# A change to a kernel

A Trainium2 kernel in raw Bass. Each change is traced through the code before it is run; then its result is given, and at the end why.

## The inputs

The reference program's inputs, by name, type and shape:

~~~text
x: float32 [4, 512, 512]
fside_BxSx1_0: float32 [4, 512, 1]
cond_2048: float32 [4, 512]
L1_cond_W_emb: float32 [512, 1024]
L1_cond_b_emb: float32 [1024]
L1_cond_g_norm: float32 [512]
L1_cond_W_qkv: float32 [512, 1536]
L1_cond_g_q: float32 [32]
L1_cond_g_k: float32 [32]
L1_cond_W_out: float32 [512, 512]
L2_cond_W_ih: float32 [512, 1536]
L2_cond_W_hh: float32 [512, 1536]
L2_cond_b_ih: float32 [1536]
L2_cond_b_hh: float32 [1536]
~~~

## The kernel

This version passes the check below. Parts that the changes do not touch are left out, as marked.

~~~python
from contextlib import ExitStack
import itertools
import concourse.bass as bass
from concourse import mybir
from concourse.alu_op_type import AluOpType as ALU
FP32 = mybir.dt.float32
FP16 = mybir.dt.float16
INT32 = mybir.dt.int32
INT16 = mybir.dt.int16
UINT16 = mybir.dt.uint16
ACT = mybir.ActivationFunctionType
AX = mybir.AxisListType
P = 128
B, S, D = 4, 512, 512
NT = S // P
NC = D // P
TOPK = 5120
HEADS = 16
DH = D // HEADS
# ... lines 20 to 24 left out
N_VALUES = S * D
PER = NT * D
HIGH_BITS, LOW_BITS = 15, 16
VECTORS = (("cond", 0, B * NC), ("fside", 16, B * NT), ("b_emb", 32, 2 * NC), ("g_norm", 40, NC),
           ("b_ih", 44, 3 * NC), ("b_hh", 56, 3 * NC))
VEC_ROWS = 68
FIRST_HIGH = B
FIRST_ABOVE = FIRST_HIGH + B * HIGH_BITS
FIRST_LOW = FIRST_ABOVE + B
# ... lines 34 to 39 stand in the diff
STARTS = [sum(LENGTHS[:q]) for q in range(len(LENGTHS))]
CHUNKS = len(LENGTHS)
CHUNK_AT = [(q, ss) for q, length in enumerate(LENGTHS) for ss in range(length)]
HALF_ROW = D // 2
ROW_GROUPS = 2
# ... lines 45 to 51 stand in the diff
row_power row_root row_rms diagonals x_turned normed_turned x_cols x_normed
projected qk_square qk_rows head_power values head_root qk_normed keys_gained
stack_high stack_low stack_turned heads_act heads_dve
scores top neg_top exp probs_turned probs_act probs_dve pv inv_weight inv_spread inv_turned inv_cols out_cols
w_out plus_o plus_w_out
# ... lines 57 to 62 left out
def count_kind(n):
    if n < FIRST_HIGH:
# ... lines 65 to 116 left out
class Kernel:
# ... lines 118 to 121 left out
        self.sem = {n: ctx.enter_context(nc.semaphore(n)) for n in SEMAPHORES}
        self.psum = ctx.enter_context(nc.psum_tensor("psum", [P, 8, 512], FP32))
        self.banks = [self.psum[:, i] for i in range(8)]
# ... lines 125 to 129 left out
    def view(self, region, at_kib, dtype, *shape):
        n = 1
        for s in shape:
            n *= s
        words = n * {FP32: 4, INT32: 4, FP16: 2, INT16: 2, UINT16: 2}[dtype] // 4
        flat = self.regions[region][:, int(at_kib * 256):int(at_kib * 256) + words]
        if dtype is not FP32:
            flat = flat.bitcast(dtype)
        names = " ".join(f"d{i}" for i in range(len(shape)))
        sizes = {f"d{i}": s for i, s in enumerate(shape[1:], 1)}
        return flat.rearrange(f"p ({names}) -> p {names}", **sizes) if len(shape) > 1 else flat
    def small(self, name, *shape, dtype=FP32):
        return self.ctx.enter_context(self.nc.sbuf_tensor(name, [P, *shape], dtype))
    def bank(self, i, *shape, at=0):
        n = 1
        for s in shape:
            n *= s
        names = " ".join(f"d{j}" for j in range(len(shape)))
        sizes = {f"d{j}": s for j, s in enumerate(shape[1:], 1)}
        flat = self.banks[i][:, at:at + n]
        return flat.rearrange(f"p ({names}) -> p {names}", **sizes) if len(shape) > 1 else flat
    def layout(self):
        view, small = self.view, self.small
        self.ident = small("ident", P)
        self.ident16 = small("ident16", P, dtype=FP16)
# ... lines 155 to 160 stand in the diff
        self.cond_rows = view("cond", 0, FP32, B, D)
        self.vec_rows = view("scratch", 0, FP32, P)[0:VEC_ROWS]
        self.vec = small("vec", VEC_ROWS)
        vec = {name: self.vec[:, at:at + n] for name, at, n in VECTORS}
        self.condT = vec["cond"].rearrange("p (b k) -> p b k", k=NC)
        self.fside = vec["fside"].rearrange("p (b t) -> p b t", t=NT)
        self.b_emb = vec["b_emb"]
        self.g_norm = vec["g_norm"]
        self.g_q = small("g_q", DH)
        self.g_k = small("g_k", DH)
        self.b_ih = vec["b_ih"].rearrange("p (g k) -> p g k", k=NC)
        self.b_hh = vec["b_hh"].rearrange("p (g k) -> p g k", k=NC)
        self.w_emb = view("cols", 0, FP32, NC, 2 * D)
        self.w_qkv = view("w_a", 0, FP32, NC, GATES * D)
        self.w_out = view("w_out", 0, FP32, NC, D)
        self.most = small("most", 2)
        self.absmax = small("absmax", 2)
# ... lines 178 to 182 left out
        self.hh = [small(f"hh_{x}", 1) for x in ("absmax", "power", "scale", "unscale")]
# ... lines 184 to 188 left out
        self.logit_scale = small("logit_scale", 1)
        self.minus_logit_scale = small("minus_logit_scale", 1)
# ... lines 191 to 196 stand in the diff
        self.v = view("work", 0, FP32, B, NT, D)
        self.flat = [self.v[:, b].rearrange("p t d -> p (t d)") for b in range(B)]
        self.neg_max, self.total = small("neg_max", B, NT), small("total", B, NT)
        self.row_scale = small("row_scale", B, NT)
        self.keys = view("w_b", 0, INT16, B, PER)
        self.lows = view("w_b", 0, UINT16, B, PER)
        self.halves = [f.bitcast(INT16).rearrange("p (n two) -> p n two", two=2) for f in self.flat]
        self.uhalves = [f.bitcast(UINT16).rearrange("p (n two) -> p n two", two=2) for f in self.flat]
        self.masks = [view("cols", 16 + 4 * b, FP16, PER // P, P) for b in range(B)]
# ... lines 206 to 216 left out
        self.pivot = small("pivot", B)
        self.neg_pivot = small("neg_pivot", B)
        self.eq = view("w_hh", 20, FP16, NT, D)
        self.prefix = view("w_hh", 12, FP32, NT, D)
        self.n_eq = small("n_eq", B, NT)
        self.n_gt = small("n_gt", B)
        self.gt_sign = small("gt_sign", B)
        self.side = [view(*place, FP16, NT, D) for place in (("scratch", 0), ("w_hh", 0), ("w_hh", 4), ("w_hh", 8))]
        self.earlier = small("earlier", B, NT)
        self.quota = small("quota", B, NT)
        self.row_eq = small("row_eq", B)
        self.squares = view("cols", 30, FP32, D)
# ... lines 229 to 235 stand in the diff
                          for place in (("cond", 0), ("rows", 0), ("rows", 8), ("rows", 16))]
        self.probs = [view("rows", 8 * b, FP32, 4, S) for b in range(B)]
        self.probT = view("work", 0, FP32, HPG, NT, S)
        self.xnT = view("work", 16, FP32, NC, S)
        self.qT = view("scratch", 0, FP16, HEADS, S)
        self.kT = view("w_b", 0, FP16, HEADS, S)
        self.values = view("w_b", 16, FP32, NT, D)
        self.oT = view("cond", 0, FP32, NC, S)
# ... lines 244 to 249 left out
        self.place = view("cond", 0, FP32, B, D)
# ... lines 251 to 262 left out
        self.rows_out = view("w_b", 0, FP32, 4, D)
        self.both = small("both", GATES, NC)
    def slots(self, i):
        return self.bank(i, COPIES, 2, B, 4)
R_BANK, Z_BANK, N_BANK, SIDE_BANK = (0, 3), (1, 4), (2, 5), (6, 7)
# ... lines 268 to 276 stand in the diff
    e.dma_start(k.w_out, k.d_w_out.rearrange("(k p) n -> p k n", p=P)).then_inc(s["w_out_in"], 16)
    e.wait_ge(s["masked"], NT * B)
    for c in range(NC):
        e.dma_start(k.w_hh_raw[:, c], k.d_w_hh[c * P:(c + 1) * P]).then_inc(s["w_hh_in"], 16)
    e.wait_ge(s["projected"], 3 * NT * B)
    e.dma_start(k.w_ih, k.d_w_ih.rearrange("(k p) n -> p k n", p=P)).then_inc(s["w_ih_in"], 16)
    e.wait_ge(s["plus_w_out"], NC * B)
    e.wait_ge(s["w_out"], NC * B)
    e.wait_ge(s["scores"], 2 * len(UNITS) * B)
    e.wait_ge(s["pv"], 2 * NC * B)
    e.dma_start(k.place.rearrange("p b d -> p (b d)"),
                k.d_cond.rearrange("b d -> (b d)").partition_broadcast(P)).then_inc(s["grid_in"], 16)
# ... lines 289 to 299 left out
def pool_program(e, k):
    s = k.sem
    e.memset(k.ident[:], 0.0).then_inc(s["const"], 1)
    e.memset(k.ident16[:], 0.0).then_inc(s["const"], 1)
    e.memset(k.ones[:], 1.0).then_inc(s["const"], 1)
    e.memset(k.ones16[:], 1.0).then_inc(s["const"], 1)
    e.memset(k.zero[:], 0.0).then_inc(s["const"], 1)
    e.wait_ge(s["const"], 5)
    for m in (k.ident, k.ident16):
        e.affine_select(out=m[:], in_=m[:], compare_op=ALU.not_equal, fill=1.0, base=0, pattern=[[-1, P]],
                        channel_multiplier=1).then_inc(s["const"], 1)
# ... lines 311 to 324 stand in the diff
            e.partition_all_reduce(k.hh[0][:], k.hh_chunk_most[:, NC:], P, bass.bass_isa.ReduceOp.max).then_inc(s["absmax"], 1)
        for t in range(NT):
            pool_keys(e, k, b, t)
            if t == 0 and b + 1 < B:
                pool_mask(e, k, b + 1)
# ... lines 330 to 334 left out
        for g in range(NC):
# ... lines 336 to 340 left out
            if b:
                e.wait_ge(s["w_out"], NC * b)
# ... lines 343 to 348 left out
def pool_mask(e, k, b):
    s = k.sem
    for t in range(NT):
        e.wait_ge(s["taken"], 4 * b + t + 1)
        e.wait_ge(s["prefix"], 2 * (4 * b + t) + 1)
        e.tensor_tensor(k.x[:, b, t], k.x[:, b, t], k.eq[:, t], ALU.add).then_inc(s["masked"], 1)
# ... lines 355 to 383 left out
    for half in range(2):
# ... lines 385 to 388 left out
    for half in range(2):
# ... lines 390 to 392 left out
        for half in range(2):
# ... lines 394 to 413 left out
def act_program(e, k):
    s = k.sem
    rows = {"cond": k.d_cond.rearrange("b (k p) -> (b k) p", p=P), "fside": k.d_fside.rearrange("b (t p) o -> (b t) (p o)", p=P),
            "b_emb": k.d_b_emb.rearrange("(k p) -> k p", p=P), "g_norm": k.d_g_norm.rearrange("(k p) -> k p", p=P),
            "b_ih": k.d_b_ih.rearrange("(k p) -> k p", p=P), "b_hh": k.d_b_hh.rearrange("(k p) -> k p", p=P)}
    for name, at, n in VECTORS:
        e.dma_start(k.vec_rows[at:at + n], rows[name]).then_inc(s["side_in"], 16)
    e.dma_start(k.g_q[:], k.d_g_q.partition_broadcast(P)).then_inc(s["small_in"], 16)
    e.dma_start(k.g_k[:], k.d_g_k.partition_broadcast(P)).then_inc(s["small_in"], 16)
    e.wait_ge(s["vec"], 1)
    e.activation(k.vec[:], k.bank(7, VEC_ROWS), ACT.Copy).then_inc(s["vec"], 1)
    for b in range(B):
        e.wait_ge(s["row_max"], b + 1)
        for t in range(NT):
            e.activation(k.v[:, b, t], k.x[:, b, t], ACT.Exp, bias=k.neg_max[:, b, t:t + 1],
# ... lines 429 to 440 stand in the diff
    act_columns(e, k, 0)
    logit_scale = act_register(e, "act_logit_scale", k.logit_scale)
    for b in range(B):
        act_attention(e, k, b, logit_scale)
    act_gru(e, k)
    for i, b in enumerate((0, 2)):
# ... lines 447 to 456 stand in the diff
        b = n % B
        e.wait_ge(s["mask_summed"], n + 1)
        e.activation(k.counts[:, b:b + 1], k.bank(b, 2)[:, 0:1], ACT.Copy).then_inc(s["sum_copied"], 1)
# ... lines 460 to 462 left out
    act_bound(e, k, COUNTS - 1)
def act_way(e, k, n):
# ... lines 465 to 473 left out
    if kind == "above":
        e.activation(k.low_shift[:, col], count, ACT.Identity, bias=k.shift[:, col]).then_inc(s["signed"], 1)
# ... lines 476 to 502 left out
def act_row_roots(e, k, b):
    s = k.sem
    e.wait_ge(s["row_rms"], 2 * b + 1)
    e.activation(k.row_rms[:, b], k.row_rms[:, b], ACT.Sqrt).then_inc(s["row_root"], 1)
def act_columns(e, k, b):
    s = k.sem
    if b == 0:
        e.wait_ge(s["prepared"], 15)
    else:
        e.wait_ge(s["pv"], 2 * NC * b)
    for c in range(NC):
        e.wait_ge(s["normed_turned"], NC * b + c + 1)
        e.activation(k.xnT[:, c], k.bank(2 + c % 2, S), ACT.Identity, scale=k.col_scale[:, c, b:b + 1],
                     bias=k.col_shift[:, c, b:b + 1]).then_inc(s["x_normed"], 1)
def act_take_projected(e, k, b, t):
    s = k.sem
    n = NT * b + t
    if n:
# ... lines 521 to 527 stand in the diff
    e.activation(k.head_power[:, t], k.head_power[:, t], ACT.Sqrt).then_inc(s["head_root"], 1)
def act_stack(e, k, b, t, i):
# ... lines 530 to 532 left out
    src = k.qk[:, t, i * HEADS:(i + 1) * HEADS].unsqueeze(2).broadcast_to([P, HEADS, 2, DH])
# ... lines 534 to 537 left out
    e.activation(hi, src, ACT.Copy).then_inc(s["stack_high"], 1)
def act_turn_stack(e, k, b, t, i):
# ... lines 540 to 542 left out
    if t == i == 0:
        e.wait_ge(s["x_cols"], NC * (b + 1))
    e.activation((k.qT, k.kT)[i][:, 0:8, t * P:(t + 1) * P], to, ACT.Copy).then_inc(s["heads_act"], 1)
# ... lines 546 to 559 left out
def act_divide(e, k, b, g):
    s = k.sem
    e.wait_ge(s["inv_turned"], NC * b + g + 1)
    e.activation(k.oT[:, g], k.bank(7, S), ACT.Copy).then_inc(s["inv_cols"], 1)
def act_attention(e, k, b, logit_scale):
    s = k.sem
    act_take_projected(e, k, b, 0)
    for t in range(1, NT):
# ... lines 568 to 576 left out
        elif t == 1:
            act_row_powers(e, k, b + 1)
        elif t == 2:
            act_row_roots(e, k, b + 1)
# ... lines 581 to 586 stand in the diff
        act_exponentials(e, k, b, n, logit_scale)
    for n, (g, t, pair) in enumerate(UNITS):
        u = len(UNITS) * b + n
# ... lines 590 to 596 left out
        e.activation(k.probT[:, 2 * pair, :, t * P:(t + 1) * P], k.bank(4, NT, P), ACT.Copy).then_inc(s["probs_act"], 1)
        if n + AHEAD < len(UNITS):
# ... lines 599 to 606 left out
def act_put(e, k, st, half):
    s = k.sem
    h = "AB"[half]
    q, ss = CHUNK_AT[st]
# ... lines 611 to 626 left out
def act_take_rows(e, k, i, bank):
# ... lines 628 to 633 left out
    e.activation(k.rows_out[:, slot, part * HALF_ROW:(part + 1) * HALF_ROW], k.bank(bank, HALF_ROW), ACT.Copy).then_inc(s["rows_out"], 1)
def act_hat(e, k, i):
# ... lines 636 to 638 left out
    if second:
        e.wait_ge(s["hat"], 2 * n + 1)
        e.activation(k.sampling[:, b, c], k.away[:, n % 2], ACT.Relu, scale=-1.0, bias=k.ones[:, 0:1]).then_inc(s["hat"], 1)
    else:
        e.wait_ge(s["grid"], 2 * B + b + 1)
        if n > 1:
            e.wait_ge(s["hat"], 2 * n - 2)
# ... lines 646 to 651 stand in the diff
    scale = act_register(e, "act_scale", k.gate_scale)
    e.wait_ge(s["gru_first"], 3)
# ... lines 654 to 656 left out
    for half in range(2):
        act_put(e, k, 0, half)
    for st in range(S):
# ... lines 660 to 676 left out
def act_sigmoid_r(e, k, st, half, unscale):
# ... lines 678 to 680 left out
    e.activation(k.mix[half][:, :, :, 3], k.rz[half][:, 0], ACT.Sigmoid, scale=unscale).then_inc(s[f"rsig{h}"], 1)
def act_give(e, k, st, half, minus_unscale):
# ... lines 683 to 685 left out
    e.activation(k.give[half][:, :, :, 2], k.rz[half][:, 1], ACT.Sigmoid, scale=minus_unscale).then_inc(s[f"give{h}"], 1)
# ... lines 687 to 689 left out
    e.wait_ge(s[f"nline{h}"], st + 1)
    e.activation(k.line[half][:, :, :, 0], k.nline[half][:, :, :, 3], ACT.Tanh, scale=unscale).then_inc(s[f"tanh{h}"], 1)
# ... lines 692 to 698 stand in the diff
    dve_weights(e, k, 1)
    dve_row_max(e, k, 3)
# ... lines 701 to 704 left out
    dve_mask(e, k, 2)
    e.wait_ge(s["diagonal"], 4 * B)
# ... lines 707 to 719 stand in the diff
        dve_attention(e, k, b)
    dve_gru(e, k)
    for b in (1, 3):
        e.wait_ge(s["last_rows"], b + 1)
        e.wait_ge(s[f"out{b}"], 16 * (NT - 1))
        e.tensor_copy(k.rows_out[:, b], k.bank(b, D)).then_inc(s["last_taken_dve"], 1)
def dve_row_max(e, k, b):
    s = k.sem
    e.wait_ge(s[f"x_in{b}"], 16)
    e.tensor_reduce(k.neg_max[:, b], k.x[:, b], AX.X, ALU.max, negate=True).then_inc(s["row_max"], 1)
def dve_weights(e, k, b):
    s = k.sem
    e.wait_ge(s["exp_rows"], 4 * (b + 1))
    e.reciprocal(k.row_scale[:, b], k.total[:, b]).then_inc(s["weighted"], 1)
    e.wait_ge(s["weighted"], 6 * b + 1)
    e.scalar_tensor_tensor(k.row_scale[:, b], k.row_scale[:, b], float(S) ** -0.5, k.fside[:, b],
                           ALU.mult, ALU.mult).then_inc(s["weighted"], 1)
# ... lines 737 to 746 stand in the diff
    e.tensor_tensor(k.gain[:], k.g_q[:], k.g_k[:], ALU.mult).then_inc(done, 1)
    e.wait_ge(s["vec"], 2)
    e.tensor_reduce(k.most[:, 0:1], k.condT.rearrange("p b k -> p (b k)"), AX.X, ALU.max,
# ... lines 750 to 755 stand in the diff
    e.wait_ge(done, 5)
    e.tensor_scalar(k.power[:].bitcast(INT32), k.guarded[:].bitcast(INT32), 0x7F800000, None, ALU.bitwise_and).then_inc(done, 1)
    e.wait_ge(done, 6)
    e.reciprocal(k.inverse[:], k.power[:]).then_inc(done, 1)
    e.wait_ge(done, 7)
    e.tensor_scalar(k.h_unscale[:], k.power[:, 0:1], 2.0 ** -12, None, ALU.mult).then_inc(done, 1)
    e.tensor_scalar(k.h_scale[:], k.inverse[:, 0:1], 2.0 ** 12, None, ALU.mult).then_inc(done, 1)
    e.tensor_scalar(k.gain[:], k.gain[:], k.inverse[:, 1:2], None, ALU.mult).then_inc(done, 1)
    e.tensor_scalar(k.minus_logit_scale[:], k.power[:, 1:2], -float(DH) ** -0.5, None, ALU.mult).then_inc(done, 1)
    e.tensor_scalar(k.logit_scale[:], k.power[:, 1:2], float(DH) ** -0.5, None, ALU.mult).then_inc(done, 1)
    e.wait_ge(done, 12)
def dve_scales(e, k):
    s = k.sem
    done = s["prepared"]
    e.wait_ge(s["sums"], 1)
    e.tensor_tensor(k.emb[:], k.bank(7, 2 * NC, B), k.b_emb.unsqueeze(2).broadcast_to([P, 2 * NC, B]), ALU.add).then_inc(done, 1)
    e.wait_ge(done, 13)
    e.tensor_scalar(k.col_scale[:], k.emb[:, :NC], 1.0, None, ALU.add).then_inc(done, 1)
    e.wait_ge(done, 14)
    e.tensor_tensor(k.col_scale[:], k.col_scale[:], k.g_norm.unsqueeze(2).broadcast_to([P, NC, B]), ALU.mult).then_inc(done, 1)
# ... lines 776 to 788 left out
def dve_search(e, k):
    s = k.sem
    dve_rank(e, k)
    for n in range(FIRST_HIGH, COUNTS):
        dve_mask(e, k, n)
# ... lines 794 to 799 stand in the diff
    e.wait_ge(s["pivot"], 1)
    e.tensor_copy(uwhole[:, :, 0], k.low[:]).then_inc(s["pivot"], 1)
    e.wait_ge(s["pivot"], 3)
    e.tensor_scalar(k.neg_pivot[:], k.pivot[:], -1.0, None, ALU.mult).then_inc(s["pivot"], 1)
def dve_rank(e, k):
# ... lines 805 to 808 left out
    e.tensor_scalar(k.lack[:], clear, -1.0, float(TOPK - N_VALUES) - 0.5, ALU.mult, ALU.add).then_inc(s["ranked"], 1)
    e.tensor_scalar(k.over[:], clear, float(N_VALUES - 2 * TOPK + 1), None, ALU.add).then_inc(s["ranked"], 1)
    e.wait_ge(s["ranked"], 1)
    e.tensor_scalar(k.bound[:], k.enough[:], 2.0, -1.0, ALU.mult, ALU.add).then_inc(s["ranked"], 1)
# ... lines 813 to 815 left out
    e.tensor_tensor(k.shift[:], k.lack[:], k.over[:], ALU.add).then_inc(s["ranked"], 1)
def dve_mask(e, k, n):
# ... lines 818 to 828 left out
    elif kind == "above":
        e.wait_ge(s["bound"], bounds_before(n - B) + 1)
        e.tensor_scalar(k.above[:, col], k.bound[:, col], 0.5, 0.5, ALU.mult, ALU.add).then_inc(s["highs"], 1)
        e.tensor_scalar(k.high[:, col], k.bound[:, col], 0.5, -0.5, ALU.mult, ALU.add).then_inc(s["highs"], 1)
# ... lines 833 to 835 left out
        e.scalar_tensor_tensor(k.lows[:, b], k.keys[:, b], k.high[:, col], k.uhalves[b][:, :, 0],
                               ALU.is_equal, ALU.mult).then_inc(s["lows"], 1)
    elif i == 0:
# ... lines 839 to 847 left out
    e.scalar_tensor_tensor(k.w16[:, c, 0].rearrange("p a n -> p (a n)"), k.w_hh_raw[:, c], k.hh[2][:], k.w_kept[:, c],
                           ALU.mult, ALU.subtract).then_inc(s["w_low"], 1)
# ... lines 850 to 860 stand in the diff
        e.wait_ge(s["quota"], q + t - 1)
        e.tensor_tensor(k.earlier[:, b, t:t + 1], k.earlier[:, b, t - 1:t], k.n_eq[:, b, t - 1:t], ALU.add).then_inc(s["quota"], 1)
# ... lines 863 to 875 stand in the diff
def dve_mask_quota(e, k, b):
    s = k.sem
    e.wait_ge(s["places"], b + 1)
    e.tensor_scalar(k.quota[:, b], k.bank(6, B, NT)[:, b], -1.0, float(TOPK), ALU.mult, ALU.add).then_inc(s["quota"], 1)
def dve_mask_taken(e, k, b):
    s = k.sem
    e.wait_ge(s["quota"], 7 * b + 8)
    e.wait_ge(s["prefix"], 8 * (b + 1))
    for t in range(NT):
        e.scalar_tensor_tensor(k.eq[:, t], k.prefix[:, t], k.quota[:, b, t:t + 1], k.eq[:, t],
                               ALU.is_le, ALU.mult).then_inc(s["taken"], 1)
def dve_row_scales(e, k, b):
    s = k.sem
    e.wait_ge(s["row_power"], NT * (b + 1))
# ... lines 890 to 895 stand in the diff
    if b:
# ... lines 897 to 905 stand in the diff
        e.tensor_copy(k.xT[:, c, b], k.bank(c % 2, S)).then_inc(s["x_cols"], 1)
def dve_take_projected(e, k, b, t):
    s = k.sem
    n = NT * b + t
    e.wait_ge(s["qk_square"], 2 * n + 2)
# ... lines 911 to 922 stand in the diff
    e.wait_ge(s["head_power"], 3 * n + 3)
    e.wait_ge(s["qk_rows"], 2 * n + 2)
    e.tensor_tensor(k.qk[:, t], k.qk[:, t], k.head_power[:, t].unsqueeze(2).broadcast_to([P, QK, DH]),
# ... lines 926 to 950 left out
def dve_maxima(e, k, b, n):
    s = k.sem
    pair = UNITS[n][2]
    cols = unit_columns(n)
    u = len(UNITS) * b + n
    if n == 0 and b:
        e.wait_ge(s["exp"], 2 * u)
    e.wait_ge(s["scores"], 2 * u + 2)
    e.tensor_reduce(k.top[:, cols], k.psum[:, 2 * pair:2 * pair + 2], AX.X, ALU.max).then_inc(s["top"], 1)
    if b == B - 1:
        e.wait_ge(s["top"], u + 1)
        e.tensor_tensor(k.neg_top[:, cols], k.top[:, cols], k.minus_logit_scale[:].broadcast_to([P, 2]), ALU.mult).then_inc(s["neg_top"], 1)
# ... lines 963 to 968 left out
def dve_scale_of(e, k, tiles, name, reduced):
    s = k.sem
    absmax, power, scale, unscale = tiles
# ... lines 972 to 980 left out
def dve_attention(e, k, b):
# ... lines 982 to 990 left out
    for t in range(1, NT):
# ... lines 992 to 1001 left out
        elif t == 2:
# ... lines 1003 to 1005 left out
    dve_stack(e, k, b, NT - 1, 0)
# ... lines 1007 to 1019 stand in the diff
            dve_maxima(e, k, b, n + AHEAD)
# ... lines 1021 to 1023 left out
        if n % 8 == 0 and n:
            e.wait_ge(s["pv"], 2 * (NC * b + g - 1) + 1)
# ... lines 1026 to 1031 stand in the diff
            if spread:
                e.wait_ge(s["inv_spread"], spread)
# ... lines 1034 to 1039 left out
def dve_place(e, k, i):
    s = k.sem
    r, b = divmod(i, B)
    place = k.place[:, b]
# ... lines 1044 to 1047 left out
    if r == 0:
        e.tensor_scalar(place, place, 1.0, 0.5, ALU.add, ALU.mult).then_inc(s["grid"], 1)
    elif r == 1:
        e.tensor_scalar(place, place, float(D - 1), float(D - 1), ALU.mult, ALU.min).then_inc(s["grid"], 1)
    else:
        e.tensor_scalar(place, place, 0.0, None, ALU.max).then_inc(s["grid"], 1)
def dve_add_states(e, k, tile, b, c):
    s = k.sem
    rows = slice(tile * P, (tile + 1) * P)
# ... lines 1057 to 1061 left out
def dve_gru(e, k):
    s = k.sem
    done = s["gru_first"]
# ... lines 1065 to 1073 left out
    for bank in R_BANK + Z_BANK:
        e.memset(k.slots(bank)[:, 0, :, :, 2], 0.0).then_inc(done, 1)
    for half in range(2):
# ... lines 1077 to 1081 left out
    for half in range(2):
        first = k.state[:, 0, 2 * half:2 * half + 2]
# ... lines 1084 to 1126 left out
def dve_high(e, k, st, half, nxt):
# ... lines 1128 to 1133 left out
    e.tensor_tensor_scan(k.parts[nxt][half][:].rearrange("p c b q -> p (c b q)"), k.give[half][:].rearrange("p c b q -> p (c b q)"),
                         k.line[half][:].rearrange("p c b q -> p (c b q)"), 0.0, ALU.mult, ALU.add).then_inc(s[f"high{h}"], 1)
def dve_line(e, k, st, half):
# ... lines 1137 to 1141 left out
    e.tensor_tensor_scan(line, k.give[half][:].rearrange("p c b q -> p (c b q)"), line, 0.0,
                         ALU.mult, ALU.add).then_inc(s[f"line{h}"], 1)
# ... lines 1144 to 1150 left out
def pe_program(e, k):
    s = k.sem
# ... lines 1153 to 1160 stand in the diff
        pe_attention(e, k, b)
    pe_gru(e, k)
    tile = NT - 1
    rows = slice(tile * P, (tile + 1) * P)
    for b in range(B):
        e.wait_ge(s["x3"], NC * (B * tile + b + 1))
        for c in range(NC):
            made = e.matmul(k.bank(b, D), k.xT[:, c, b, rows], k.sampling[:, b, c], start=(c == 0), stop=(c == NC - 1))
# ... lines 1169 to 1181 stand in the diff
    s = k.sem
    b = n % B
    if cs[0] == 0:
# ... lines 1185 to 1187 left out
    for c in cs:
        made = e.matmul(k.bank(b, 2), k.masks[b][:, c], k.ones16[:, 0:2], start=(c == 0), stop=(c == PER // P - 1))
    if cs[-1] == PER // P - 1:
        made.then_inc(s["mask_summed"], 1)
# ... lines 1192 to 1197 stand in the diff
    e.matmul(k.bank(4 + b, 4)[:, 2:3], k.ones16[:], k.counts[:, b:b + 1], start=True, stop=True).then_inc(s["counted"], 1)
def pe_search(e, k):
    for n in range(COUNTS):
        pe_count(e, k, n, range(PAIRS_AHEAD))
        if n and n != FIRST_HIGH:
            pe_sum(e, k, n - 1)
        pe_count(e, k, n, range(PAIRS_AHEAD, PER // P))
        if n == FIRST_HIGH - 1:
            pe_sum(e, k, n)
    pe_sum(e, k, COUNTS - 1)
def pe_places(e, k, b):
# ... lines 1209 to 1213 left out
    elif b > 1:
        e.wait_ge(s["out_cols"], NC * (b - 1))
    e.matmul(places[:, b], k.before[:], k.n_eq[:, b], start=True, stop=False)
    e.wait_ge(s["quota"], 7 * b + 7)
    e.matmul(places[:, b], k.ones[:], k.earlier[:, b], start=False, stop=True).then_inc(s["places"], 1)
def pe_columns(e, k, b):
    s = k.sem
# ... lines 1221 to 1241 stand in the diff
    for i in outputs:
        bank = 3 * (t % 2) + i
        if t == 0:
            e.wait_ge(s["x_normed"], NC * (b + 1))
            e.wait_ge(s["x_cols"], NC * (b + 1))
            if b == 0 and i == 0:
                e.wait_ge(s["w_qkv_in"], 16)
        elif t == 1:
            if b and i:
                e.wait_ge(s[("probs_act", "probs_dve")[i - 1]], len(UNITS) * b)
        elif i < 2:
            e.wait_ge(s["qk_rows"], 2 * (n - 2) + i + 1)
        else:
            e.wait_ge(s["values"], n - 1)
        for c in range(NC):
            made = e.matmul(k.bank(bank, D), k.xnT[:, c, t * P:(t + 1) * P], k.w_qkv[:, c, i * D:(i + 1) * D],
                            start=(c == 0), stop=(c == NC - 1))
        made.then_inc(s["projected"], 1)
def pe_turn_stack(e, k, b, t, i):
# ... lines 1261 to 1264 left out
    for half in range(2):
        to = k.banks[6 + half][:].bitcast(FP16).rearrange("p (h n) -> p h n", h=8)
        if t == i == half == 0 and b + 1 < B:
            e.wait_ge(s["quota"], 7 * (b + 1) + 8)
        if t or i:
            e.wait_ge(s[("heads_act", "heads_dve")[half]], n)
        elif b:
            e.wait_ge(s[("out_cols", "inv_cols")[half]], NC * b)
# ... lines 1273 to 1285 stand in the diff
            elif m == 2:
                e.wait_ge(s["values"], n + 3)
            else:
# ... lines 1289 to 1297 stand in the diff
    u = len(UNITS) * b + n
    if n == 0:
        e.wait_ge(s["heads_act"], TURNS * (b + 1))
        e.wait_ge(s["heads_dve"], TURNS * (b + 1))
    for i in range(2):
        h = g * HPG + 2 * pair + i
        if n >= 2:
            e.wait_ge(s["exp"], 2 * (u - 2) + i + 1)
        elif b:
            e.wait_ge(s["plus_w_out"], NC * (b - 1) + 2 * pair + i + 1)
        elif n == 0:
            e.wait_ge(s["qk_rows"], 2 * NT)
            e.wait_ge(s["values"], NT)
        e.matmul(k.bank(2 * pair + i, S), k.qT[:, h, t * P:(t + 1) * P], k.kT[:, h], start=True, stop=True).then_inc(s["scores"], 1)
def pe_turn(e, k, b, n):
# ... lines 1313 to 1315 left out
    for i in range(2):
        slot, bank = 2 * pair + i, 4 + i
# ... lines 1318 to 1323 left out
        for kt in range(NT):
            made = e.transpose(k.bank(bank, NT, P)[:, kt], k.probs[b][:, slot, kt * P:(kt + 1) * P], k.ident[:])
        made.then_inc(s["probs_turned"], 1)
def pe_weighted_values(e, k, b, g, half, kt):
# ... lines 1328 to 1338 left out
    for i in range(HPG):
        h = g * HPG + i
        made = e.matmul(k.banks[6][DH * i:DH * i + DH, queries], k.values[:, kt, h * DH:(h + 1) * DH], k.probT[:, i, kt, queries],
                        start=(kt == 0), stop=(kt == NT - 1), tile_position=(0, DH * i))
    if kt == NT - 1:
        made.then_inc(s["pv"], 1)
def pe_divide(e, k, b, g):
# ... lines 1346 to 1352 left out
    for t in range(NT):
        made = e.matmul(k.bank(7, S)[:, t * P:(t + 1) * P], k.oT[:, g, t * P:(t + 1) * P], k.ident[:], start=True, stop=True)
    made.then_inc(s["inv_turned"], 1)
def pe_attention(e, k, b):
    pe_project(e, k, b, 0, (0, 1, 2))
    if b + 1 < B:
        pe_places(e, k, b + 1)
    for t in range(1, NT):
# ... lines 1361 to 1379 stand in the diff
        pe_turn(e, k, b, n)
        if n >= 4:
# ... lines 1382 to 1393 left out
def pe_gate_products(e, k, q, j, products, number):
# ... lines 1395 to 1402 left out
    for c in products:
        made = e.matmul(k.bank(SIDE_BANK[number % 2], B * LENGTHS[q]), k.w_ih[:, c, block * P:(block + 1) * P],
# ... lines 1405 to 1416 left out
def pe_row_products(e, k, i, products, number):
# ... lines 1418 to 1425 left out
    for c in products:
        made = e.matmul(k.bank(SIDE_BANK[number % 2], HALF_ROW), k.xT[:, c, b, tile * P:(tile + 1) * P], k.sampling[:, b, c, cols],
# ... lines 1428 to 1430 left out
def pe_gru(e, k):
# ... lines 1432 to 1436 left out
    for st in range(S):
        now = st % 2
        started, ready = set(), set()
        for u in GRU_UNITS:
# ... lines 1441 to 1451 left out
            first = (h, g) not in started
# ... lines 1453 to 1460 left out
            for ch in range(2):
                for c in range(2):
                    for part in range(2):
                        made = e.matmul(k.slots(bank)[:, :, ch, :, 0:2], k.w16[:, 2 * read + c, part, NC * "rzn".index(g) + 2 * half + ch],
# ... lines 1465 to 1499 left out
~~~

## The check

Each version is built for the chip and then run in the instruction-level simulator with its race detector on. The run must end, and the outputs must be finite and agree with the reference within bounds. A version can fail by a data race, a semaphore race, a deadlock, NaN or inf, wrong values, a read of memory that it has not written, or a refusal by the build. The simulator fills memory that was never written with NaN and refuses most reads of bytes that still belong to an earlier tile.

## Change 1, to the kernel above

~~~diff
--- before.py
+++ after.py
@@ -34,6 +34,12 @@
 COUNTS = FIRST_LOW + B * LOW_BITS
 UNITS = [(g, t, pair) for g in range(NC) for t in range(NT) for pair in range(2)]
 AHEAD = 2
+def values_in_turn(b, t):
+    return b > 0 or t < 2
+def projected_count(b, t, i):
+    if values_in_turn(b, t):
+        return 3 * (NT * b + t) + i + 1
+    return (9 + t if i == 2 else 2 * (t + 1) + i + 1)
 TURNS = 2 * NT
 LONG = 64
 LENGTHS = [32, 32] + [LONG] * ((S - 64) // LONG)
@@ -45,7 +51,7 @@
 COPIES = 5
 SEMAPHORES = """
 x_in0 x_in1 x_in2 x_in3 side_in cond_in small_in w_hh_in w_emb_in w_qkv_in w_out_in w_ih_in grid_in out0 out1 out2 out3
-const vec row_max weighted exp_rows diagonal keys_act keys_dve
+const vec emb_products emb_rows row_max weighted exp_rows diagonal keys_act keys_dve
 prepared sums absmax hh_most hh_scale w_high w_low w_kept
 mask_made mask_summed sum_copied counted ranked signed bound highs lows
 pivot gt_sign equal quota places prefix taken masked
@@ -155,6 +161,7 @@
         self.ones = small("ones", P)
         self.ones16 = small("ones16", P, dtype=FP16)
         self.zero = small("zero", 1)
+        self.warm = small("warm", B + 2)
         self.before = small("before", P)
         self.feature = small("feature", NC)
         self.x = view("rows", 0, FP32, B, NT, D)
@@ -191,6 +198,7 @@
         self.w_hh_raw = view("w_hh", 0, FP32, NC, GATES * D)
         self.w16 = view("w_hh", 0, FP16, NC, 2, GATES * NC, P)
         self.w_kept = view("rows", 0, FP16, NC, GATES * D)
+        self.emb_rows = view("scratch", 4, FP32, 2 * D)[0:B]
         self.emb = small("emb", 2 * NC, B)
         self.col_scale = small("col_scale", NC, B)
         self.col_shift = self.emb[:, NC:]
@@ -229,7 +237,7 @@
         self.row_power = small("row_power", B, NT)
         self.row_rms = small("row_rms", B, NT)
         self.xT = view("cols", 0, FP32, NC, B, S)
-        self.diagonal = view("work", 24, FP32, NT, P)
+        self.diagonal = [view(*place, FP32, NT, P) for place in (("work", 24), ("w_hh", 12), ("rows", 4), ("rows", 12))]
         self.qk = view("work", 0, FP32, NT, QK, DH)
         self.sq_qk = view("work", 24, FP32, QK, DH)
         self.stacks_of = [[view("work", 28, FP16, HEADS, 4, DH), view(*place, FP16, HEADS, 4, DH)]
@@ -268,9 +276,10 @@
 def sp_program(e, k):
     s = k.sem
     e.dma_start(k.x[:, 0], k.d_x[0].rearrange("(t p) d -> p t d", p=P)).then_inc(s["x_in0"], 16)
-    e.dma_start(k.cond_rows.rearrange("p b d -> p (b d)"),
-                k.d_cond.rearrange("b d -> (b d)").partition_broadcast(P)).then_inc(s["cond_in"], 16)
     for b in range(1, B):
+        if b == 2:
+            e.dma_start(k.cond_rows.rearrange("p b d -> p (b d)"),
+                        k.d_cond.rearrange("b d -> (b d)").partition_broadcast(P)).then_inc(s["cond_in"], 16)
         e.dma_start(k.x[:, b], k.d_x[b].rearrange("(t p) d -> p t d", p=P)).then_inc(s[f"x_in{b}"], 16)
     e.dma_start(k.w_emb, k.d_w_emb.rearrange("(k p) n -> p k n", p=P)).then_inc(s["w_emb_in"], 16)
     e.dma_start(k.w_qkv, k.d_w_qkv.rearrange("(k p) n -> p k n", p=P)).then_inc(s["w_qkv_in"], 16)
@@ -311,14 +320,13 @@
     e.affine_select(out=k.before[:], in_=k.ones[:], compare_op=ALU.is_gt, fill=0.0, base=0, pattern=[[1, P]],
                     channel_multiplier=-1).then_inc(s["const"], 1)
     e.iota(k.feature[:], [[P, NC]], base=0, channel_multiplier=1, allow_small_or_imprecise_dtypes=True).then_inc(s["const"], 1)
-    e.wait_ge(s["prepared"], 3)
-    e.partition_all_reduce(k.absmax[:], k.most[:], P, bass.bass_isa.ReduceOp.max).then_inc(s["absmax"], 1)
     for b in range(B):
         for t in range(NT):
             e.wait_ge(s["weighted"], 6 * b + 3 + t)
             e.affine_select(out=k.v[:, b, t, t * P:(t + 1) * P], in_=k.v[:, b, t, t * P:(t + 1) * P], compare_op=ALU.not_equal,
                             fill=LOWEST, base=0, pattern=[[-1, P]], channel_multiplier=1).then_inc(s["diagonal"], 1)
-    pool_mask(e, k, 0)
+    e.wait_ge(s["prepared"], 3)
+    e.partition_all_reduce(k.absmax[:], k.most[:], P, bass.bass_isa.ReduceOp.max).then_inc(s["absmax"], 1)
     for b in range(B):
         if b == B - 1:
             e.wait_ge(s["hh_most"], NC + 1)
@@ -429,12 +437,14 @@
                          accum_out=k.total[:, b, t:t + 1]).then_inc(s["exp_rows"], 1)
         if b:
             act_keys(e, k, b - 1, NT)
+    act_embed(e, k)
     act_keys(e, k, B - 1, NT // 2)
     act_search(e, k)
     e.wait_ge(s["pivot"], 4)
     for b in range(B):
         e.activation(k.side[b].rearrange("p t d -> p (t d)"), k.flat[b], ACT.Sign,
                      bias=k.neg_pivot[:, b:b + 1], accum_out=k.gt_sign[:, b:b + 1]).then_inc(s["gt_sign"], 1)
+    act_table(e, k, B, ACT.Sqrt)
     e.wait_ge(s["gt_sign"], B)
     act_row_powers(e, k, 0)
     act_row_roots(e, k, 0)
@@ -447,10 +457,17 @@
         e.wait_ge(s["last_rows"], b + 1)
         e.wait_ge(s[f"out{b}"], 16 * (NT - 1))
         e.activation(k.rows_out[:, b], k.bank(b, D), ACT.Copy).then_inc(s["last_taken_act"], 1)
+def act_table(e, k, i, function):
+    e.activation(k.warm[:, i:i + 1], k.ones[:, 0:1], function)
 def act_keys(e, k, b, tiles):
     s = k.sem
     e.wait_ge(s["diagonal"], 4 * b + tiles)
     e.activation(k.keys[:, b, :tiles * D], k.halves[b][:, :tiles * D, 1], ACT.Copy).then_inc(s["keys_act"], 1)
+def act_embed(e, k):
+    s = k.sem
+    for half in range(2):
+        e.wait_ge(s["emb_products"], half + 1)
+        e.activation(k.emb_rows[:, half * D:(half + 1) * D], k.banks[4 + half][0:B, :], ACT.Copy).then_inc(s["emb_rows"], 1)
 def act_search(e, k):
     s = k.sem
     for n in range(COUNTS):
@@ -521,7 +538,7 @@
         e.wait_ge(s["head_power"], 3 * n - 2)
     for i in range(2):
         bank = 3 * (t % 2) + i
-        e.wait_ge(s["projected"], 3 * n + i + 1)
+        e.wait_ge(s["projected"], projected_count(b, t, i))
         e.activation(k.sq_qk[:, i * HEADS:(i + 1) * HEADS], k.bank(bank, HEADS, DH), ACT.Square).then_inc(s["qk_square"], 1)
         e.activation(k.qk[:, t, i * HEADS:(i + 1) * HEADS], k.bank(bank, HEADS, DH), ACT.Copy).then_inc(s["qk_rows"], 1)
     e.wait_ge(s["head_power"], 3 * n + 2)
@@ -581,6 +598,7 @@
     act_turn_stack(e, k, b, NT - 2, 1)
     act_stack(e, k, b, NT - 1, 0)
     act_stack(e, k, b, NT - 1, 1)
+    act_table(e, k, b, ACT.Exp)
     act_turn_stack(e, k, b, NT - 1, 0)
     act_turn_stack(e, k, b, NT - 1, 1)
     for n in range(AHEAD):
@@ -646,6 +664,7 @@
         e.activation(k.away[:, n % 2], k.place[:, b], ACT.Abs, scale=-1.0, bias=k.feature[:, c:c + 1]).then_inc(s["hat"], 1)
 def act_gru(e, k):
     s = k.sem
+    act_table(e, k, B + 1, ACT.Sigmoid)
     e.wait_ge(s["hh_scale"], 8)
     unscale = act_register(e, "act_unscale", k.gate_unscale)
     minus_unscale = act_register(e, "act_minus_unscale", k.minus_gate_unscale)
@@ -692,7 +711,6 @@
 def dve_program(e, k):
     s = k.sem
     dve_row_max(e, k, 0)
-    dve_prepare(e, k)
     dve_row_max(e, k, 1)
     dve_weights(e, k, 0)
     dve_row_max(e, k, 2)
@@ -707,13 +725,10 @@
     e.tensor_copy(k.keys[:, B - 1, PER // 2:], k.halves[B - 1][:, PER // 2:, 1]).then_inc(s["keys_dve"], 1)
     e.wait_ge(s["keys_dve"], 1)
     dve_mask(e, k, 3)
+    dve_prepare_most(e, k)
     dve_search(e, k)
     e.memset(k.earlier[:, :, 0:1], 0.0).then_inc(s["quota"], 1)
-    dve_mask_equal(e, k, 0)
-    dve_mask_prefix(e, k, 0)
-    dve_mask_quota(e, k, 0)
-    dve_mask_taken(e, k, 0)
-    dve_scales(e, k)
+    dve_first_mask(e, k)
     dve_row_scales(e, k, 0)
     dve_columns(e, k, 0)
     for b in range(B):
@@ -737,10 +752,11 @@
     e.wait_ge(s["weighted"], 6 * b + 2)
     if b == 0:
         e.wait_ge(s["cond_in"], 16)
+        e.wait_ge(s["vec"], 2)
     for t in range(NT):
         e.scalar_tensor_tensor(k.v[:, b, t], k.v[:, b, t], k.row_scale[:, b, t:t + 1], k.cond_rows[:, b],
                                ALU.mult, ALU.mult).then_inc(s["weighted"], 1)
-def dve_prepare(e, k):
+def dve_prepare_most(e, k):
     s = k.sem
     done = s["prepared"]
     e.wait_ge(s["small_in"], 32)
@@ -750,6 +766,9 @@
                     apply_absolute_value=True).then_inc(done, 1)
     e.wait_ge(done, 1)
     e.tensor_reduce(k.most[:, 1:2], k.gain[:], AX.X, ALU.max, apply_absolute_value=True).then_inc(done, 1)
+def dve_prepare(e, k):
+    s = k.sem
+    done = s["prepared"]
     e.wait_ge(s["absmax"], 1)
     e.tensor_scalar(k.guarded[:, 0:1], k.absmax[:, 0:1], 1.0, None, ALU.max).then_inc(done, 1)
     e.tensor_scalar(k.guarded[:, 1:2], k.absmax[:, 1:2], 2.0 ** -60, None, ALU.max).then_inc(done, 1)
@@ -794,6 +813,7 @@
     bounds = B * (HIGH_BITS + LOW_BITS)
     whole = k.pivot[:].bitcast(INT16).rearrange("p (n two) -> p n two", two=2)
     uwhole = k.pivot[:].bitcast(UINT16).rearrange("p (n two) -> p n two", two=2)
+    dve_prepare(e, k)
     e.wait_ge(s["bound"], bounds)
     e.tensor_scalar(k.low[:], k.bound[:], 0.5, -0.5, ALU.mult, ALU.add).then_inc(s["pivot"], 1)
     e.tensor_copy(whole[:, :, 1], k.high[:]).then_inc(s["pivot"], 1)
@@ -850,11 +870,14 @@
 def dve_mask_equal(e, k, b):
     s = k.sem
     q = 7 * b + 1
-    e.wait_ge(s["gt_sign"], b + 1)
     if b:
+        e.wait_ge(s["gt_sign"], b + 1)
         e.wait_ge(s["masked"], NT * b)
+    else:
+        e.wait_ge(s["pivot"], 3)
     for t in range(NT):
-        e.tensor_scalar(k.eq[:, t], k.side[b][:, t], 0.0, 0.0, ALU.is_equal, ALU.add,
+        source, level = (k.side[b], 0.0) if b else (k.v[:, b], k.pivot[:, b:b + 1])
+        e.tensor_scalar(k.eq[:, t], source[:, t], level, 0.0, ALU.is_equal, ALU.add,
                         accum_out=k.n_eq[:, b, t:t + 1]).then_inc(s["equal"], 1)
     e.wait_ge(s["equal"], 4 * (b + 1))
     for t in range(1, NT):
@@ -863,13 +886,33 @@
     e.wait_ge(s["quota"], q + 3)
     e.tensor_tensor(k.row_eq[:, b:b + 1], k.earlier[:, b, NT - 1:NT], k.n_eq[:, b, NT - 1:NT], ALU.add).then_inc(s["quota"], 1)
     e.wait_ge(s["quota"], q + 4)
+    if b == 0:
+        e.wait_ge(s["gt_sign"], 1)
     e.tensor_scalar(k.n_gt[:, b:b + 1], k.gt_sign[:, b:b + 1], k.row_eq[:, b:b + 1], float(PER),
                     ALU.subtract, ALU.add).then_inc(s["quota"], 1)
     e.wait_ge(s["quota"], q + 5)
     e.scalar_tensor_tensor(k.earlier[:, b], k.n_gt[:, b:b + 1].broadcast_to([P, NT]), 0.5, k.earlier[:, b],
                            ALU.mult, ALU.add).then_inc(s["quota"], 1)
+def dve_first_mask(e, k):
+    s = k.sem
+    dve_mask_equal(e, k, 0)
+    for t in range(NT):
+        e.tensor_tensor_scan(k.prefix[:, t], k.eq[:, t], k.zero[:].broadcast_to([P, D]), 0.0, ALU.add, ALU.add).then_inc(s["prefix"], 1)
+    dve_scales(e, k)
+    dve_mask_quota(e, k, 0)
+    for t in range(NT):
+        e.wait_ge(s["quota"], 8)
+        e.wait_ge(s["prefix"], t + 1)
+        e.scalar_tensor_tensor(k.eq[:, t], k.prefix[:, t], k.quota[:, 0, t:t + 1], k.eq[:, t],
+                               ALU.is_le, ALU.mult).then_inc(s["taken"], 1)
+        e.scalar_tensor_tensor(k.x[:, 0, t], k.side[0][:, t], 0.0, k.x[:, 0, t], ALU.is_gt, ALU.add).then_inc(s["prefix"], 1)
+        e.wait_ge(s["taken"], t + 1)
+        e.wait_ge(s["prefix"], NT + t + 1)
+        e.tensor_tensor(k.x[:, 0, t], k.x[:, 0, t], k.eq[:, t], ALU.add).then_inc(s["masked"], 1)
 def dve_mask_prefix(e, k, b):
     s = k.sem
+    if b == 2:
+        e.wait_ge(s["normed_turned"], NC * b)
     for t in range(NT):
         e.scalar_tensor_tensor(k.x[:, b, t], k.side[b][:, t], 0.0, k.x[:, b, t], ALU.is_gt, ALU.add).then_inc(s["prefix"], 1)
         e.tensor_tensor_scan(k.prefix[:, t], k.eq[:, t], k.zero[:].broadcast_to([P, D]), 0.0, ALU.add, ALU.add).then_inc(s["prefix"], 1)
@@ -890,6 +933,10 @@
     e.tensor_scalar(k.row_rms[:, b], k.row_power[:, b], 1.0 / D, EPS, ALU.mult, ALU.add).then_inc(s["row_rms"], 1)
     e.wait_ge(s["row_root"], b + 1)
     e.reciprocal(k.row_rms[:, b], k.row_rms[:, b]).then_inc(s["row_rms"], 1)
+def dve_diagonals(e, k, b):
+    s = k.sem
+    for t in range(NT):
+        e.tensor_scalar(k.diagonal[b][:, t], k.ident[:], k.row_rms[:, b, t:t + 1], None, ALU.mult).then_inc(s["diagonals"], 1)
 def dve_columns(e, k, b):
     s = k.sem
     e.wait_ge(s["row_rms"], 2 * b + 2)
@@ -897,9 +944,8 @@
         e.wait_ge(s["pv"], 2 * NC * b)
     else:
         e.wait_ge(s["gt_sign"], B)
-    for t in range(NT):
-        e.tensor_scalar(k.diagonal[:, t], k.ident[:], k.row_rms[:, b, t:t + 1], None, ALU.mult).then_inc(s["diagonals"], 1)
     if b == 0:
+        dve_diagonals(e, k, b)
         e.wait_ge(s["row_power"], NT)
     for c in range(NC):
         e.wait_ge(s["x_turned"], NC * b + c + 1)
@@ -911,12 +957,16 @@
     if n:
         e.wait_ge(s["qk_normed"], n)
     e.tensor_reduce(k.head_power[:, t], k.sq_qk, AX.X, ALU.add).then_inc(s["head_power"], 1)
-    e.wait_ge(s["projected"], 3 * n + 3)
-    e.tensor_copy(k.values[:, t], k.bank(3 * (t % 2) + 2, D)).then_inc(s["values"], 1)
+    if values_in_turn(b, t):
+        dve_values(e, k, b, t)
     e.wait_ge(s["head_power"], 3 * n + 1)
     e.tensor_scalar(k.head_power[:, t], k.head_power[:, t], 1.0 / DH, EPS, ALU.mult, ALU.add).then_inc(s["head_power"], 1)
     e.wait_ge(s["head_root"], n + 1)
     e.reciprocal(k.head_power[:, t], k.head_power[:, t]).then_inc(s["head_power"], 1)
+def dve_values(e, k, b, t):
+    s = k.sem
+    e.wait_ge(s["projected"], projected_count(b, t, 2))
+    e.tensor_copy(k.values[:, t], k.bank(3 * (t % 2) + 2, D)).then_inc(s["values"], 1)
 def dve_norm_heads(e, k, b, t):
     s = k.sem
     n = NT * b + t
@@ -1007,13 +1057,17 @@
     dve_stack(e, k, b, NT - 1, 1)
     if b:
         dve_out_adds(e, k, b - 1, (0, 1))
+    else:
+        dve_values(e, k, b, NT - 2)
+        dve_values(e, k, b, NT - 1)
     dve_turn_stack(e, k, b, NT - 1, 0)
     dve_turn_stack(e, k, b, NT - 1, 1)
     if b:
         dve_out_adds(e, k, b - 1, (2,))
+    dve_maxima(e, k, b, 0)
+    if b:
         dve_out_adds(e, k, b - 1, (3,))
-    for n in range(AHEAD):
-        dve_maxima(e, k, b, n)
+    dve_maxima(e, k, b, 1)
     for n, (g, t, pair) in enumerate(UNITS):
         u = len(UNITS) * b + n
         if n + AHEAD < len(UNITS):
@@ -1026,6 +1080,8 @@
         if n % 8 == 4 and n > 4:
             e.wait_ge(s["pv"], 2 * (NC * b + g))
         e.tensor_copy(k.probT[:, 2 * pair + 1, :, t * P:(t + 1) * P], k.bank(5, NT, P)).then_inc(s["probs_dve"], 1)
+        if n == 2 and b + 1 < B:
+            dve_diagonals(e, k, b + 1)
         if n % 8 == 7:
             e.wait_ge(s["exp"], 2 * u + 2)
             spread = NC * b + g
@@ -1153,8 +1209,9 @@
     e.wait_ge(s["const"], 9)
     e.wait_ge(s["side_in"], 16 * len(VECTORS))
     e.transpose(k.bank(7, VEC_ROWS), k.vec_rows, k.ident[0:VEC_ROWS, 0:VEC_ROWS]).then_inc(s["vec"], 1)
+    pe_embed(e, k)
     pe_search(e, k)
-    pe_embed(e, k)
+    pe_embed_columns(e, k)
     pe_places(e, k, 0)
     pe_columns(e, k, 0)
     for b in range(B):
@@ -1169,13 +1226,19 @@
         made.then_inc(s["last_rows"], 1)
 def pe_embed(e, k):
     s = k.sem
-    e.wait_ge(s["signed"], COUNTS - FIRST_HIGH)
     e.wait_ge(s["w_emb_in"], 16)
     e.wait_ge(s["vec"], 2)
+    for half in range(2):
+        for c in range(NC):
+            made = e.matmul(k.banks[4 + half][0:B, :], k.condT[:, :, c], k.w_emb[:, c, half * D:(half + 1) * D],
+                            start=(c == 0), stop=(c == NC - 1))
+        made.then_inc(s["emb_products"], 1)
+def pe_embed_columns(e, k):
+    s = k.sem
+    e.wait_ge(s["signed"], COUNTS - FIRST_HIGH)
     ss = k.bank(7, 2 * NC, B)
     for j in range(2 * NC):
-        for c in range(NC):
-            made = e.matmul(ss[:, j], k.w_emb[:, c, j * P:(j + 1) * P], k.condT[:, :, c], start=(c == 0), stop=(c == NC - 1))
+        made = e.transpose(ss[:, j], k.emb_rows[:, j * P:(j + 1) * P], k.ident[0:B, 0:B])
     made.then_inc(s["sums"], 1)
 PAIRS_AHEAD = 10
 def pe_count(e, k, n, cs):
@@ -1192,6 +1255,8 @@
 def pe_sum(e, k, n):
     s = k.sem
     b = n % B
+    if n == 0:
+        e.wait_ge(s["emb_rows"], 2)
     e.wait_ge(s["sum_copied"], n + 1)
     if n == FIRST_HIGH - 1:
         e.wait_ge(s["vec"], 2)
@@ -1221,21 +1286,23 @@
     e.wait_ge(s["masked"], NT * (b + 1))
     if b == 0:
         e.wait_ge(s["bound"], B * (HIGH_BITS + LOW_BITS))
-    for c in range(NC):
-        raw, nrm = k.bank(c % 2, S), k.bank(2 + c % 2, S)
-        if c >= 2:
-            e.wait_ge(s["x_cols"], NC * b + c - 1)
-        elif b:
-            e.wait_ge(s["exp"], 2 * len(UNITS) * b)
-        for t in range(NT):
-            made = e.transpose(raw[:, t * P:(t + 1) * P], k.x[:, b, t, c * P:(c + 1) * P], k.ident[:])
-        made.then_inc(s["x_turned"], 1)
-        e.wait_ge(s["diagonals"], NT * (b + 1))
-        if c >= 2:
-            e.wait_ge(s["x_normed"], NC * b + c - 1)
-        for t in range(NT):
-            made = e.matmul(nrm[:, t * P:(t + 1) * P], k.x[:, b, t, c * P:(c + 1) * P], k.diagonal[:, t], start=True, stop=True)
-        made.then_inc(s["normed_turned"], 1)
+    for first in range(0, NC, 2):
+        for c in (first, first + 1):
+            if c >= 2:
+                e.wait_ge(s["x_cols"], NC * b + c - 1)
+            elif b:
+                e.wait_ge(s["exp"], 2 * len(UNITS) * b)
+            for t in range(NT):
+                made = e.transpose(k.bank(c % 2, S)[:, t * P:(t + 1) * P], k.x[:, b, t, c * P:(c + 1) * P], k.ident[:])
+            made.then_inc(s["x_turned"], 1)
+        for c in (first, first + 1):
+            e.wait_ge(s["diagonals"], NT * (b + 1))
+            if c >= 2:
+                e.wait_ge(s["x_normed"], NC * b + c - 1)
+            for t in range(NT):
+                made = e.matmul(k.bank(2 + c % 2, S)[:, t * P:(t + 1) * P], k.x[:, b, t, c * P:(c + 1) * P], k.diagonal[b][:, t],
+                                start=True, stop=True)
+            made.then_inc(s["normed_turned"], 1)
 def pe_project(e, k, b, t, outputs):
     s = k.sem
     n = NT * b + t
@@ -1273,13 +1340,15 @@
         for h in range(8):
             made = e.transpose(to[:, h], stack[:, half * 8 + h].rearrange("p a d -> p (a d)"), k.ident16[:])
         made.then_inc(s["stack_turned"], 1)
-def pe_out_matmuls(e, k, b, ms):
+def pe_out_matmuls(e, k, b, ms, cs=range(NC)):
     s = k.sem
     e.wait_ge(s["out_cols"], NC * (b + 1))
     if b == 0:
         e.wait_ge(s["w_out_in"], 16)
     for m in ms:
-        if b < B - 1:
+        if cs[0]:
+            pass
+        elif b < B - 1:
             n = NT * (b + 1)
             if m < 2:
                 e.wait_ge(s["qk_rows"], 2 * (n + 2) + m + 1)
@@ -1289,9 +1358,10 @@
                 e.wait_ge(s["qk_rows"], 2 * (n + 3) + 1)
         elif m == 0:
             e.wait_ge(s["exp"], 2 * len(UNITS) * B)
-        for c in range(NC):
+        for c in cs:
             made = e.matmul(k.bank(m, S), k.w_out[:, c, m * P:(m + 1) * P], k.oT[:, c], start=(c == 0), stop=(c == NC - 1))
-        made.then_inc(s["w_out"], 1)
+        if cs[-1] == NC - 1:
+            made.then_inc(s["w_out"], 1)
 def pe_scores(e, k, b, n):
     s = k.sem
     g, t, pair = UNITS[n]
@@ -1361,19 +1431,25 @@
         pe_project(e, k, b, t, (0,))
         if t > 1:
             pe_turn_stack(e, k, b, t - 2, 1)
-        pe_project(e, k, b, t, (1, 2))
+        pe_project(e, k, b, t, (1, 2) if values_in_turn(b, t) else (1,))
         pe_turn_stack(e, k, b, t - 1, 0)
     if b:
         pe_out_matmuls(e, k, b - 1, (0,))
+    else:
+        pe_project(e, k, b, NT - 2, (2,))
     pe_turn_stack(e, k, b, NT - 2, 1)
     if b:
         pe_out_matmuls(e, k, b - 1, (1, 2))
+    else:
+        pe_project(e, k, b, NT - 1, (2,))
     pe_turn_stack(e, k, b, NT - 1, 0)
     pe_turn_stack(e, k, b, NT - 1, 1)
     if b:
-        pe_out_matmuls(e, k, b - 1, (3,))
-    for n in range(AHEAD):
-        pe_scores(e, k, b, n)
+        pe_out_matmuls(e, k, b - 1, (3,), range(0, 2))
+    pe_scores(e, k, b, 0)
+    if b:
+        pe_out_matmuls(e, k, b - 1, (3,), range(2, NC))
+    pe_scores(e, k, b, 1)
     for n, (g, t, pair) in enumerate(UNITS):
         if n + AHEAD < len(UNITS):
             pe_scores(e, k, b, n + AHEAD)
~~~

### Trace

1. The diff, in order.
 - Helpers `values_in_turn` and `projected_count`; semaphores `emb_products` and `emb_rows`; tile `warm` (6 columns).
 - `emb_rows` at scratch 4 KiB; `diagonal` becomes four buffers.
 - SP issues the `cond_rows` DMA before x[2]. Pool moves `partition_all_reduce` after the diagonal fills and drops `pool_mask(0)`.
 - ACT gains `act_embed` (banks 4, 5), table warmers and new `projected` counts.
 - DVE splits `dve_prepare`, adds `dve_first_mask`, early `dve_diagonals`, late `dve_values` for b=0, and reorders `dve_out_adds(3)` with `dve_maxima`.
 - PE embeds before the search and transposes after it (bank 7), pairs the column loop, delays two value projections, and splits output matmul m=3.

2. `projected` counts for b=0. PE issues t=0: 1, 2, 3; t=1: 4, 5, 6; t=2: 7, 8; t=3: 9, 10; then value tile 2 is 11 and tile 3 is 12. The helper gives 2*3+0+1=7 and 8, then 9 and 10, and 9+2=11, 9+3=12. All match, and b=1 resumes at 13 = 3*4+0+1.

3. Can the late value projections deadlock or overwrite a bank? Tile 2 goes to bank 2 and waits `values` >= n-1 = 1; tile 3 goes to bank 5 and waits >= 2. DVE copies tiles 0 and 1 in turn, so both waits are met. DVE's `dve_values(2)` and `(3)` come after `dve_stack(NT-1, 1)`, and PE reaches both projections without needing them. Scores n=0 waits `values` >= NT before banks 0 to 3 are reused. Closed.

4. Embedding. `pe_embed` waits `w_emb_in` and `vec` >= 2, then writes partitions 0..3 of banks 4 and 5. ACT waits `emb_products` 1, then 2, and copies to scratch 4..8 KiB (2*512*4 = 4096 bytes). `pe_sum(0)` is the first printed reuse of bank 4 and waits `emb_rows` >= 2. The masks sit at cols 16..32 and `w_emb` at cols 0..16. `side[0]` takes scratch 0..4, so the rows survive until `pe_embed_columns`, which is ordered after them by that same wait. Each transpose takes [4,128] with `ident[0:B, 0:B]` and gives [128,4]. Bank 7 is guarded by `signed`. ACT reaches `act_embed` after `act_keys(2)`, which needs only Pool and DVE weighting, so no circle forms.

5. Removed waits: `dve_prepare` used to make DVE wait `vec` >= 2 before `dve_weights(0)`. Now `dve_weights(0)` reads `k.fside` in the first `scalar_tensor_tensor`, and the new `e.wait_ge(s["vec"], 2)` stands after it. Is that read unordered against the ACT copy into `k.vec`? `dve_weights(0)` first waits `exp_rows` >= 4. The fourth increment comes from an Exp that ACT issues after the `vec` copy. The Trainium skill says ScalarE's queue is strict FIFO and engine-attached increments fire on completion; the kernel's counted semaphores also need one engine's completions in order. The fourth Exp's increment therefore follows the copy. The late wait is redundant rather than the only guard.

6. `prepared` counts. `dve_prepare_most` gives 1, 2, 3 and waits `vec` itself. Pool waits 3 and increments `absmax`. `dve_prepare`, after the search loop, waits `absmax` 1 and goes to 5, 6, 7 and 12; `dve_scales` continues at 13. Pool reaches the reduction after fills that depend on DVE weights issued before `dve_prepare_most`. No cycle.

7. `dve_first_mask`. `pivot` >= 3 means both halves of the pivot are written. `eq` is `v[:, 0] == pivot`, with an fp32 per-partition scalar, equivalent to Sign giving zero. `gt_sign` 1 is awaited before `n_gt` and so before `side[0]` is read. `quota` runs: memset 1, three adds 4, `row_eq` 5, `n_gt` 6, `earlier` 7, quota 8. PE's `places` needs 7, after `sums`, and `dve_scales` waits `sums` before DVE waits `places`: the same order on both engines. `prefix` is 1..4 for scans, then NT+t+1 for the adds: 5..8. The batch-1 Pool wait of 2*4+1=9 still fits. `masked` reaches 4 by DVE; `dve_mask_equal(1)` waits 4 before DVE releases Pool through `taken` 5, so increments of the two engines do not mix.

8. Diagonal buffers, 4*128*4 = 2048 bytes each.
 - b=0 at work 24..26 overlays `v[3]`; `gt_sign` B is awaited.
 - b=1 at w_hh 12..14 overlays `prefix`. It is written at n=2 of attention 0. `prefix` of batch 2 now waits `normed_turned` >= 8, the end of columns(1). The `w_hh_raw` DMA waits `masked` 16, later in that chain.
 - b=2 at rows 4..6, in attention 1: `probs[0]` is dead, `stacks_of[1]` uses rows 0..4, and `probs[1]` uses 8..16.
 - b=3 at rows 12..14, in attention 2: `stacks_of[2]` uses 8..12, `probs[2]` uses 16..24, `w_kept` uses 0..12.

9. Does `dve_diagonals(b+1)` read `row_rms` without a wait? It has none of its own. The call that forms `row_rms` for b+1 is in left-out lines; ACT's matching roots are printed at t=2. If DVE's side matches, the t=3 `head_power` waits on later DVE work and the whole PE/ACT round to `probs_turned` come between. Placement itself is not printed.

10. `pe_columns` in pairs. c=0 and 1 use banks 0 to 3 after `exp` 64*b; c=2 waits `x_cols` 4b+1 and `x_normed` 4b+1; c=3 waits 4b+2 on each. DVE and ACT drain c in order, needing only `x_turned` and `normed_turned` 4b+c+1. PE's `diagonals` wait is 4(b+1), and for b>0 those were written during the previous attention.

11. Split m=3 accumulates in bank 3 with c=0,1, then scores n=0 in banks 0 and 1, then c=2,3. `start` is only at c=0, and only c=3 increments `w_out`. Scores 0 waits `plus_w_out` 1 and 2 of that batch, done by the earlier `(0, 1)` adds. DVE takes maxima 0 (banks 0, 1), then adds 3, then maxima 1; scores 1 waits for adds 2 and 3. No circle: PE's second half waits on nothing DVE does after maxima 0. The first half keeps the bank-3 guard `qk_rows` 2*(n+3)+1; the second follows it on PE.

12. The warmers write six distinct unread columns from `ones`, which are ordered through `vec` 1 and PE's `const` 9. Indices reach B+1 = 5 in a tile of 6.

13. Forecast: no printed line yields a fault. The riskiest new access is the `fside` read ahead of its `vec` wait, closed by `exp_rows` >= 4; the early `row_rms` read is next, with some residual doubt from left-out lines. A pass is expected.

Verdict before the run: it passes the check (chance of passing: 80 in 100).

### Result

The version passed the check. It also gave the right result on a Trainium2 chip.

## Why change 1 passed

A near version failed with a data race:

~~~text
RaceCondition: Single-core race (core 0)
WRITE(region_work) without proper synchronization with prior op WRITE(region_work) which is DVE instruction #315, but this WRITE is only synchronized with DVE instructions through #313.
Prior Instruction I-61173 : DVE TensorScalarPtr out=[dt.float32@region_work_set+6272:[[8256, 128], [1, 128]]] in=[dt.float32@ident_set:[[128, 128], [1, 128]], dt.float32@row_rms_set+5:[[16, 128], [1, 1]]] op0=AluOpType.mult reverse0=False op1=AluOpType.bypass reverse1=False apply_transpose=False is_tensor_scalar_addr=False is_scalar_tensor_tensor=False is_tensor_tensor_scan=False negate_second_output=False  update:S[diagonals]++1
[cut]
~~~

From that version to this one (the hunks that bear on the fault; 2 others are left out):

~~~diff
--- before.py
+++ after.py
@@ -238,5 +238,5 @@
         self.row_rms = small("row_rms", B, NT)
         self.xT = view("cols", 0, FP32, NC, B, S)
-        self.diagonal = view("work", 24, FP32, NT, P)
+        self.diagonal = [view(*place, FP32, NT, P) for place in (("work", 24), ("w_hh", 12), ("rows", 4), ("rows", 12))]
         self.qk = view("work", 0, FP32, NT, QK, DH)
         self.sq_qk = view("work", 24, FP32, QK, DH)
@@ -907,4 +912,6 @@
 def dve_mask_prefix(e, k, b):
     s = k.sem
+    if b == 2:
+        e.wait_ge(s["normed_turned"], NC * b)
     for t in range(NT):
         e.scalar_tensor_tensor(k.x[:, b, t], k.side[b][:, t], 0.0, k.x[:, b, t], ALU.is_gt, ALU.add).then_inc(s["prefix"], 1)
@@ -930,5 +937,5 @@
     s = k.sem
     for t in range(NT):
-        e.tensor_scalar(k.diagonal[:, t], k.ident[:], k.row_rms[:, b, t:t + 1], None, ALU.mult).then_inc(s["diagonals"], 1)
+        e.tensor_scalar(k.diagonal[b][:, t], k.ident[:], k.row_rms[:, b, t:t + 1], None, ALU.mult).then_inc(s["diagonals"], 1)
 def dve_columns(e, k, b):
     s = k.sem
@@ -1294,5 +1301,5 @@
                 e.wait_ge(s["x_normed"], NC * b + c - 1)
             for t in range(NT):
-                made = e.matmul(k.bank(2 + c % 2, S)[:, t * P:(t + 1) * P], k.x[:, b, t, c * P:(c + 1) * P], k.diagonal[:, t],
+                made = e.matmul(k.bank(2 + c % 2, S)[:, t * P:(t + 1) * P], k.x[:, b, t, c * P:(c + 1) * P], k.diagonal[b][:, t],
                                 start=True, stop=True)
             made.then_inc(s["normed_turned"], 1)
~~~

The change could most easily have broken at `if n == 2 and b + 1 < B: dve_diagonals(e, k, b + 1)`, because attention b is still filling `probT`. `probT` starts at work 0; its head 3 begins at word 3 * 4 * 512 = 6144, exactly 24 KiB.

The near version kept one `diagonal` there. The message's write at +6272 = 6144 + 128, with `row_rms_set+5`, is batch 1, t = 1. The second write is cut. Likely it is the n = 3 copy into `k.probT[:, 2 * pair + 1, :, t * P:(t + 1) * P]` (pair 1, t = 1), which covers words 6272 to 6399 for its first key tile. The rule, from the message: two DVE writes to the same bytes need synchronization between them; here the later write was synchronized with DVE only through #313, and the diagonal write is #315.

`self.diagonal = [...]` moves the early writes out: w_hh 12, rows 4 and rows 12 for batches 1, 2 and 3. Only batch 0 keeps work 24, written before attention 0 and after `gt_sign` reaches B. In the earlier kernel `dve_columns` wrote it, for b > 0, after `e.wait_ge(s["pv"], 2 * NC * b)`, when `probT` was dead.

w_hh 12 is also `prefix`, so `e.wait_ge(s["normed_turned"], NC * b)` holds batch 2's scans until PE's eighth product group has read batch 1's diagonals.

The trace in hindsight. Step 8 decided it: it places all four buffers and cites the `normed_turned` >= 8 wait. Step 8 has gaps: it does not say that the old place lies inside the live `probT`, nor when `prefix` of batch 1 dies, and it does not order `w_kept` (rows 0..12) against batch 2's buffer at rows 4..6. Step 13 ranked the `fside` read as riskiest, while the near run failed at the diagonal. Step 9 rested on left-out lines for where `row_rms` of the next batch is formed, and said so. The pass settles that doubt and the order of `w_kept` for this schedule; the chip run gave the right result too.

To carry over. When a write is moved earlier into an overlaid region, list every view alive at the new time by word range, and check that each reuse of its new place waits for the last reader.
